# A change to a kernel

A Trainium2 kernel in raw Bass. Each change is traced through the code before it is run; then its result is given, and at the end why.

## The inputs

The reference program's inputs, by name, type and shape:

~~~text
L0_attn_a_x: float32 [16, 256, 128]
L0_attn_a_w_qkv: float32 [384, 128]
L0_attn_a_b_qkv: float32 [384]
L0_attn_a_w_out: float32 [128, 128]
L0_attn_a_b_out: float32 [128]
L0_attn_a_omega: float32 [2, 16, 8, 32]
L0_attn_a_quad_nodes: float32 [2]
L0_attn_a_quad_weights: float32 [2]
L0_attn_b_ln_g: float32 [128]
L0_attn_b_ln_b: float32 [128]
L0_attn_b_in_proj_w: float32 [512, 128]
L0_attn_b_conv_w: float32 [256, 1, 4]
L0_attn_b_conv_b: float32 [256]
L0_attn_b_x_proj_w: float32 [40, 256]
L0_attn_b_dt_proj_w: float32 [256, 8]
L0_attn_b_dt_proj_b: float32 [256]
L0_attn_b_A_log: float32 [256, 16]
L0_attn_b_D: float32 [256]
L0_attn_b_out_proj_w: float32 [128, 256]
L0_attn_b_glu_w: float32 [256, 128]
L0_attn_b_glu_b: float32 [256]
L0_ffn_w_gate: float32 [352, 128]
L0_ffn_w_up: float32 [352, 128]
L0_ffn_w_down: float32 [128, 352]
~~~

## The kernel

This version passes the check below. Parts that the changes do not touch are left out, as marked.

~~~python
from contextlib import ExitStack
import concourse.bass as bass
from concourse import mybir
ALU = mybir.AluOpType
ACT = mybir.ActivationFunctionType
AXIS = mybir.AxisListType
F32 = mybir.dt.float32
BF16 = mybir.dt.bfloat16
U32 = mybir.dt.uint32
P = 128
C = 128
BATCH, SEQ = 16, 256
SEQS = 2
TILES = SEQS * SEQ // P
TOK = SEQS * SEQ
GROUPS = BATCH // SEQS
HEADS, HD = 16, 8
NODES, FEAT = 2, 32
PAIRS = HEADS // 2
PH = NODES * FEAT
CHUNKS = SEQ // P
HID = 352
FP4_BLOCK = 16
HCH = [(0, 128), (128, 128), (256, 96)]
INNER, STATES, TAPS, RANK = 256, 16, 4, 8
DT = INNER // P
SLOTS = SEQS * PAIRS
PARTS = 3
BC = 2 * STATES
LN_EPS = 1e-5
EXP_LOW, EXP_HIGH = 2.0611536224385579e-09, 4.8516519540979028e+08
EXPONENT = 0x7F800000
ROUND = 1.5 * 2.0 ** 22
assert SLOTS == STATES
class Group:
    def __init__(self, register, offset):
        self.register, self.offset = register, offset
    def times(self, factor, plus):
        constant = self.offset * factor + plus
        return constant if self.register is None else self.register * factor + constant
class Events:
    def __init__(self, sem, per_group, unit):
        self.sem, self.per_group, self.unit = sem, per_group, unit
    def at(self, group, n):
        return group.times(self.per_group * self.unit, (2 * self.per_group + n) * self.unit)
def build(nc, x_in, w_qkv_t, b_qkv, w_out_t, b_out, omega_t, nodes, weights, ln_g, ln_b, in_w,
# ... lines 47 to 49 left out
    def sb(name, shape, dtype=F32):
        return ctx.enter_context(nc.sbuf_tensor(name, shape, dtype))
    def sem(name):
        return ctx.enter_context(nc.semaphore(name))
    every_event = []
    def events(name, per_group, unit=1):
        e = Events(sem(name), per_group, unit)
        every_event.append(e)
        return e
    with ctx:
        bank = ctx.enter_context(nc.psum_tensor("bank", [P, 8, 512], F32))
# ... lines 61 to 63 left out
        spread = sb("spread", [PARTS * BC, BC, P], BF16)
        minus_half = sb("minus_half", [P, P])
        plus_half = sb("plus_half", [P, 1])
        wqkv = sb("wqkv", [P, 3 * C])
# ... lines 68 to 96 left out
        xab = sb("xab", [P, TILES, C])
# ... lines 98 to 100 left out
        qk_sq = sb("qk_sq", [P, TILES, 2 * C])
        rnorm = sb("rnorm", [P, TILES * 2 * HEADS])
        vext = sb("vext", [P, TILES, HEADS, HD + 1])
        znt = sb("znt", [P, SEQS, 2, SEQ])
# ... lines 105 to 152 left out
            def __init__(self, name):
                self.stats = sb(name + "_stats", [P, TILES, 6])
                self.mean_var = sb(name + "_mv", [P, TILES, 2])
                self.rstd = sb(name + "_rstd", [P, TILES])
                self.counted = events(name + "_counted", 1)
                self.var = events(name + "_var", 1)
                self.eps = events(name + "_eps", 1)
                self.dev = events(name + "_rstd_ready", 1)
                self.normed = events(name + "_normed", TILES)
        class Quant:
            def __init__(self, name, n):
                self.n, self.blocks = n, n // FP4_BLOCK
                self.scale = sb(name + "_scale", [P, self.blocks])
                self.inv = sb(name + "_inv", [P, self.blocks])
                self.rounded = sb(name + "_rounded", [P, n])
                self.magic = magic[:, 0:n]
        class Ffn:
            def __init__(self, name):
                self.norm = Norm(name + "_ln")
                self.xq = sb(name + "_xq", [P, TILES * C])
                self.xqt = sb(name + "_xqt", [P, TOK])
                self.quant_x = Quant(name + "_qx", TILES * C)
                self.tanh = sb(name + "_tanh", [P, 2, HID])
                self.h = sb(name + "_h", [P, 2, HID])
                self.hq = sb(name + "_hq", [P, 2, HID])
                self.ht = sb(name + "_ht", [P, 2, 3, P])
                self.quant_h = Quant(name + "_qh", 2 * HID)
                self.steps = events(name + "_vector_steps", 7 + 2 * 8)
                self.x_rounded = events(name + "_x_rounded", 1)
                self.xq_done = events(name + "_xq", 1)
                self.xt_ps = events(name + "_xt_in_psum", 1)
                self.xt = events(name + "_xt", 1)
                self.gu_ps = events(name + "_gate_up_in_psum", 2)
                self.tanh_done = events(name + "_tanh", 2)
                self.gu_used = events(name + "_gate_up_used", 2)
                self.h_rounded = events(name + "_h_rounded", 2)
                self.hq_done = events(name + "_hq", 2)
                self.ht_ps = events(name + "_ht_in_psum", 2)
                self.ht_done = events(name + "_ht", 2)
                self.down_ps = events(name + "_down_in_psum", 1)
                self.result = events(name + "_result", 1)
        norm_a = Norm("a_ln")
        norm_o = Norm("b_outer_ln")
        norm_i = Norm("b_inner_ln")
        ffn_a = Ffn("a_ffn")
        ffn_b = Ffn("b_ffn")
        x_loaded = events("x_loaded", 1, 16)
        stored = events("stored", 1, 16)
        residual = events("a_residual_plus_bias", 1)
        xnt_ps = events("a_xnt_in_psum", 1)
        xnt = events("a_xnt", 1)
        qkv_ps = events("a_qkv_in_psum", TILES)
        qk_done = events("a_qk_biased", TILES)
        v_done = events("a_v_biased", TILES)
        squared = events("a_squared", TILES)
        sumsq = events("a_sum_of_squares", 1)
        sumsq_max = events("a_sum_guarded", 1)
        rnorm_done = events("a_rnorm", 1)
        zn_done = events("a_zn", SEQS)
        znt_ps = events("a_znt_in_psum", SEQS)
        znt_done = events("a_znt", SEQS)
        proj_ps = events("a_proj_in_psum", SLOTS)
        exp_done = events("a_exp", SLOTS)
        sq_done = events("a_proj_squared", SLOTS)
        clipped = events("a_exp_clipped", SLOTS)
        feat_done = events("a_features", SLOTS)
        s_ps = events("a_scores_in_psum", SLOTS)
        s_diag_done = events("a_scores_masked", SLOTS)
        s_cross_done = events("a_scores_cross", SLOTS)
        ctx_ps = events("a_context_in_psum", SLOTS)
        den_steps = events("a_denominator_steps", 2 * SEQS)
        att_done = events("a_attention", SEQS)
        att_t_ps = events("a_attention_t_in_psum", 1)
        att_t_done = events("a_attention_t", 1)
        proj_out_ps = events("a_out_proj_in_psum", 1)
        x1_done = events("a_x1", 1)
        x2_done = ffn_a.result
        xskip_done = events("b_x_plus_skip", 1)
        xnt_b_ps = events("b_xnt_in_psum", 1)
        xnt_b_done = events("b_xnt", 1)
        conv_ps = events("b_conv_in_psum", DT)
        half_x_done = events("b_half_x", DT)
        tanh_x_done = events("b_tanh_x", DT)
        u_done = events("b_u", DT)
        z_ps = events("b_z_in_psum", DT)
        tanh_z_done = events("b_tanh_z", DT)
        silu_z_done = events("b_silu_z", DT)
        xdbl_ps = events("b_x_dbl_in_psum", 1)
        rank_done = events("b_rank_rows", 1)
        hi_done = events("b_bc_high", 1)
        rest1_done = events("b_bc_rest", 1)
        mid_done = events("b_bc_middle", 1)
        mid2_done = events("b_bc_middle_below", 1)
        rest2_done = events("b_bc_rest_of_rest", 1)
        parts_done = events("b_bc_parts", 1)
        dt_ps = events("b_dt_in_psum", DT)
        dt_abs_done = events("b_dt_abs", DT)
        dt_pos_done = events("b_dt_positive", DT)
        dt_exp_done = events("b_dt_exp", 1)
        dt_log_done = events("b_dt_log", 1)
        dt_done = events("b_dt", 1)
        dtu_done = events("b_dtu", 1)
        bc_ps = events("b_bc_spread_in_psum", STATES)
        decay_done = events("b_decay", STATES)
        c_row_done = events("b_c_row", STATES)
        drive_done = events("b_drive", STATES)
        state_done = events("b_state", STATES)
        read_done = events("b_read_out", STATES)
        y_ps = events("b_y_in_psum", STATES)
        y_skip_done = events("b_y_plus_skip", DT)
        y_done = events("b_y", 1)
        mix_ps = events("b_mix_in_psum", 1)
        gelu_done = events("b_gelu", 1)
# ... lines 266 to 273 left out
        def tiles_of(dram, group):
            start = group.times(TILES, 0)
            rows = dram[start:start + TILES] if group.register is None else dram[bass.ds(start, TILES)]
            return rows.rearrange("j p c -> p j c")
        def turns(engine, body):
            body(Group(None, 0), Group(None, -1), True, False)
            with engine.Fori(1, GROUPS) as i:
                body(Group(i, 0), Group(i, -1), True, True)
            body(Group(None, GROUPS), Group(None, GROUPS - 1), False, True)
        carried = sem("waits_carried")
        def carry_wait(engine):
            engine.sem_inc(carried, 1)
        block = ctx.enter_context(nc.Block())
        @block.sync
        def _(sp):
            def load(dst, src):
                sp.dma_start(dst, src).then_inc(loaded, 16)
                loaded_n[0] += 16
# ... lines 292 to 329 left out
            def body(ga, gb, with_a, with_b):
                if with_a:
                    sp.wait_ge(norm_a.normed.sem, norm_a.normed.at(ga, 0))
                    carry_wait(sp)
                    sp.wait_ge(residual.sem, residual.at(ga, 0))
                    carry_wait(sp)
                    sp.dma_start(xa[:], tiles_of(x_tiles, ga)).then_inc(x_loaded.sem, 16)
                if with_b:
                    sp.wait_ge(ffn_b.result.sem, ffn_b.result.at(gb, 1))
                    carry_wait(sp)
                    sp.dma_start(tiles_of(out_tiles, gb), x4[:]).then_inc(stored.sem, 16)
            turns(sp, body)
            sp.wait_ge(stored.sem, stored.at(Group(None, GROUPS), 0))
        @block.gpsimd
        def _(pool):
            n = 0
            for tile, value in ((ident, 0.0), (causal, 1.0), (stack_id, 0.0), (minus_half, -0.5),
                                (plus_half, 0.5)):
                pool.memset(tile[:], value).then_inc(built, 1)
# ... lines 349 to 358 left out
            n += 2
            for k in range(PARTS):
                pool.affine_select(out=stack_id[:], in_=stack_id[:], compare_op=ALU.not_equal,
                                   fill=1.0, base=-BC * k, pattern=[[-1, BC]],
                                   channel_multiplier=1).then_inc(built, 1)
                n += 1
                pool.wait_ge(built, n)
            pool.tensor_copy(spread[:], stack_id[:].unsqueeze(2).broadcast_to([PARTS * BC, BC, P])
                             ).then_inc(built, 1)
            n += 1
            pool.wait_ge(loaded, loaded_n[0])
            pool.tensor_scalar(root2s[:], node[:], 0.0, 2.0, ALU.max, ALU.mult).then_inc(built, 1)
            pool.tensor_scalar(minus_s[:], node[:], -1.0, 0.0, ALU.mult, ALU.add).then_inc(built, 1)
            pool.tensor_scalar(scale_f[:], scale_f[:], 0.0, 1.0, ALU.max, ALU.mult).then_inc(
                built, 1)
            n += 3
            pool.wait_ge(built, n)
            pool.tensor_tensor(root2s[:], root2s[:], plus_half[:], ALU.pow).then_inc(built, 1)
            pool.tensor_tensor(scale_f[:], scale_f[:], plus_half[:], ALU.pow).then_inc(built, 1)
            n += 2
            pool.wait_ge(built, n)
            pool.tensor_scalar(scale_f[:], scale_f[:], 1.0 / FEAT, 0.0, ALU.mult, ALU.add
                               ).then_inc(built, 1)
            n += 1
            assert n == BUILT
            pool.wait_ge(built, n)
            def deviation(norm, group):
                pool.wait_ge(norm.var.sem, norm.var.at(group, 1))
                carry_wait(pool)
                pool.tensor_scalar(norm.rstd[:], norm.mean_var[:, :, 1], LN_EPS, 1.0,
                                               ALU.add, ALU.mult).then_inc(norm.eps.sem, 1)
                pool.wait_ge(norm.eps.sem, norm.eps.at(group, 1))
                pool.tensor_tensor(norm.rstd[:], norm.rstd[:], minus_half[:, 0:TILES],
                                               ALU.pow).then_inc(norm.dev.sem, 1)
            def scale_hidden(f, group, pair):
                q = f.quant_h
                pool.wait_ge(f.h_rounded.sem, f.h_rounded.at(group, pair + 1))
                pool.wait_ge(f.ht_ps.sem, f.ht_ps.at(group, pair))
                pool.tensor_tensor(
                    blocks(f.hq[:].rearrange("p t n -> p (t n)")),
                    blocks(q.rounded[:]), across(q.scale[:], q.blocks), ALU.mult).then_inc(
                        f.hq_done.sem, 1)
            def body(ga, gb, with_a, with_b):
                if with_a:
                    deviation(norm_a, ga)
                    pool.wait_ge(x_loaded.sem, x_loaded.at(ga, 1))
                    pool.tensor_tensor(
                        xab[:], xa[:], bout[:].unsqueeze(1).broadcast_to([P, TILES, C]), ALU.add).then_inc(
                            residual.sem, 1)
                if with_b:
                    deviation(norm_o, gb)
                    pool.wait_ge(norm_o.normed.sem, norm_o.normed.at(gb, TILES))
                    pool.tensor_tensor(xskip[:], x2[:], skip[:], ALU.add).then_inc(
                        xskip_done.sem, 1)
                    deviation(norm_i, gb)
                if with_a:
                    pool.wait_ge(sumsq.sem, sumsq.at(ga, 1))
                    carry_wait(pool)
                    pool.tensor_scalar(rnorm[:], rnorm[:], 1e-24, 1.0, ALU.max,
                                                    ALU.mult).then_inc(sumsq_max.sem, 1)
                    pool.wait_ge(sumsq_max.sem, sumsq_max.at(ga, 1))
                    pool.tensor_tensor(rnorm[:], rnorm[:], minus_half[:], ALU.pow).then_inc(
                        rnorm_done.sem, 1)
                if with_b:
                    pool.wait_ge(dt_log_done.sem, dt_log_done.at(gb, 1))
                    pool.wait_ge(dt_pos_done.sem, dt_pos_done.at(gb, DT))
                    pool.tensor_tensor(dt[:], dt_abs[:], dt_pos[:], ALU.add).then_inc(
                        dt_done.sem, 1)
                    pool.wait_ge(dt_done.sem, dt_done.at(gb, 1))
                    pool.wait_ge(u_done.sem, u_done.at(gb, DT))
                    pool.tensor_tensor(dtu[:], dt[:], u[:], ALU.mult).then_inc(dtu_done.sem, 1)
                    for s in range(STATES):
                        pool.wait_ge(state_done.sem, state_done.at(gb, s + 1))
                        pool.wait_ge(c_row_done.sem, c_row_done.at(gb, s + 1))
                        pool.wait_ge(y_ps.sem, y_ps.at(gb, s - 1))
                        pool.tensor_tensor(
                            read[:, s % 2], state[:, s % 2],
                            c_row[:, s % 2].unsqueeze(1).broadcast_to([P, DT, TOK]), ALU.mult).then_inc(
                                read_done.sem, 1)
                    pool.wait_ge(y_skip_done.sem, y_skip_done.at(gb, DT))
                    pool.wait_ge(silu_z_done.sem, silu_z_done.at(gb, DT))
                    pool.tensor_tensor(y[:], y[:], silu_z[:], ALU.mult).then_inc(y_done.sem, 1)
                if with_a:
                    deviation(ffn_a.norm, ga)
                if with_b:
                    deviation(ffn_b.norm, gb)
                for pair in range(2):
                    if with_a:
                        scale_hidden(ffn_a, ga, pair)
                    if with_b:
                        scale_hidden(ffn_b, gb, pair)
            turns(pool, body)
        @block.scalar
        def _(act):
            act.wait_ge(loaded, loaded_n[0])
            act.activation(neg_a[:], neg_a[:], ACT.Exp).then_inc(exp_a, 1)
            act.wait_ge(turned, 1)
            act.activation(wgate[:], bank[:, 0, 0:HID], ACT.Copy).then_inc(copied, 1)
            act.activation(wup[:], bank[:, 1, 0:HID], ACT.Copy).then_inc(copied, 1)
            act.activation(wdown[:, 0:2], bank[:, 2, 0:2 * P].rearrange("p (k c) -> p k c", c=P),
                           ACT.Copy, scale=0.5).then_inc(copied, 1)
            act.activation(wdown[0:96, 2], bank[0:96, 2, 2 * P:3 * P], ACT.Copy, scale=0.5
                           ).then_inc(copied, 1)
            for k in range(DT):
                act.activation(taps_t[:, k], bank[:, 3 + k].rearrange("p (t c) -> p t c", c=P),
                               ACT.Copy).then_inc(copied, 1)
            def features_in(ga, s):
                act.wait_ge(proj_ps.sem, proj_ps.at(ga, s + 1))
                act.wait_ge(feat_done.sem, feat_done.at(ga, s - 1))
                act.activation(expf[:, s % 2], bank[:, 0], ACT.Exp,
                                           bias=minus_s[:], scale=root2s[:]).then_inc(
                                               exp_done.sem, 1)
                act.activation(sqf[:, s % 2], bank[:, 0], ACT.Square).then_inc(sq_done.sem, 1)
            def decay_in(gb, s):
                if s == 0:
                    act.wait_ge(dt_done.sem, dt_done.at(gb, 1))
                act.wait_ge(state_done.sem, state_done.at(gb, s - 1))
                for k in range(DT):
                    last = act.activation(
                        decay[:, s % 2, k, :, 1:],
                        dt[:, k].rearrange("p (b t) -> p b t", b=SEQS)[:, :, 1:], ACT.Exp,
                        scale=neg_a[:, k, s:s + 1])
                last.then_inc(decay_done.sem, 1)
            def c_out(gb, s):
                act.wait_ge(bc_ps.sem, bc_ps.at(gb, s + 1))
                act.wait_ge(read_done.sem, read_done.at(gb, s - 1))
                act.activation(c_row[:, s % 2], bank[:, 5], ACT.Copy).then_inc(c_row_done.sem, 1)
            def cross(ga, s):
                act.wait_ge(s_diag_done.sem, s_diag_done.at(ga, s + 1))
                act.wait_ge(ctx_ps.sem, ctx_ps.at(ga, s - 1))
                act.activation(
                    s_cross[:, s % 2], bank[:, 1:3, CHUNKS * P:(CHUNKS + 1) * P], ACT.Copy).then_inc(
                        s_cross_done.sem, 1)
            def ffn_tanh(f, group, pair):
                act.wait_ge(f.gu_ps.sem, f.gu_ps.at(group, pair + 1))
                act.wait_ge(f.gu_used.sem, f.gu_used.at(group, pair))
                act.activation(f.tanh[:], bank[:, 0:2, 0:HID], ACT.Tanh, scale=0.5).then_inc(
                    f.tanh_done.sem, 1)
            def ffn_ht(f, group, pair):
                act.wait_ge(f.ht_ps.sem, f.ht_ps.at(group, pair + 1))
                act.activation(f.ht[:, :, 0:2],
                               bank[:, 4:6, 0:2 * P].rearrange("p b (k t) -> p b k t", t=P), ACT.Copy)
                act.activation(f.ht[0:96, :, 2], bank[0:96, 4:6, 2 * P:3 * P], ACT.Copy).then_inc(
                    f.ht_done.sem, 1)
            def body(ga, gb, with_a, with_b):
                if with_a:
                    act.wait_ge(xnt_ps.sem, xnt_ps.at(ga, 1))
                    act.activation(xnt_a[:], bank[:, 0], ACT.Copy).then_inc(xnt.sem, 1)
                if with_b:
                    act.wait_ge(xnt_b_ps.sem, xnt_b_ps.at(gb, 1))
                    act.activation(
                        xnt_b[:, :, TAPS - 1:], bank[:, 5].rearrange("p (b t) -> p b t", b=SEQS),
                        ACT.Identity, scale=lng[:], bias=lnb[:]).then_inc(xnt_b_done.sem, 1)
                if with_a:
                    for t in range(TILES):
                        act.wait_ge(qk_done.sem, qk_done.at(ga, t + 1))
                        act.activation(qk_sq[:, t], qk[:, t], ACT.Square).then_inc(squared.sem, 1)
                if with_b:
                    for k in range(DT):
                        act.wait_ge(conv_ps.sem, conv_ps.at(gb, k + 1))
                        act.activation(half_x[:, k], bank[:, 6 + k], ACT.Identity,
                                                      scale=0.5, bias=convb[:, k:k + 1]).then_inc(
                                                          half_x_done.sem, 1)
                        act.activation(tanh_x[:, k], bank[:, 6 + k], ACT.Tanh,
                                                      scale=0.5, bias=convb[:, k:k + 1]).then_inc(
                                                          tanh_x_done.sem, 1)
                    for k in range(DT):
                        act.wait_ge(z_ps.sem, z_ps.at(gb, k + 1))
                        act.activation(tanh_z[:, k], bank[:, 5 + k], ACT.Tanh,
                                                      scale=0.5).then_inc(tanh_z_done.sem, 1)
                if with_a:
                    for b in range(SEQS):
                        act.wait_ge(znt_ps.sem, znt_ps.at(ga, b + 1))
                        act.activation(
                            znt[:, b], bank[:, b].rearrange("p (k t) -> p k t", k=2), ACT.Copy).then_inc(
                                znt_done.sem, 1)
                    features_in(ga, 0)
                if with_b:
                    act.wait_ge(xdbl_ps.sem, xdbl_ps.at(gb, 1))
                    act.activation(rank[96:96 + RANK], bank[96:96 + RANK, 7],
                                                ACT.Copy).then_inc(rank_done.sem, 1)
                    act.activation(bc_parts[:], bank[0:96, 7], ACT.Copy).then_inc(hi_done.sem, 1)
                    act.wait_ge(rest1_done.sem, rest1_done.at(gb, 1))
                    act.activation(bc_parts[32:64], bc_rest[32:64], ACT.Copy).then_inc(
                        mid_done.sem, 1)
                    act.activation(bc_parts[64:96], bc_rest[64:96], ACT.Copy).then_inc(
                        mid2_done.sem, 1)
                    act.wait_ge(rest2_done.sem, rest2_done.at(gb, 1))
                    act.activation(bc_parts[64:96], bc_rest[64:96], ACT.Copy).then_inc(
                        parts_done.sem, 1)
                    for k in range(DT):
                        act.wait_ge(dt_ps.sem, dt_ps.at(gb, k + 1))
                        act.activation(dt_abs[:, k], bank[:, 5 + k], ACT.Abs,
                                                      bias=bdt[:, k:k + 1]).then_inc(
                                                          dt_abs_done.sem, 1)
                    act.wait_ge(dt_abs_done.sem, dt_abs_done.at(gb, DT))
                    act.activation(dt_abs[:], dt_abs[:], ACT.Exp, scale=-1.0).then_inc(
                        dt_exp_done.sem, 1)
                    act.wait_ge(dt_exp_done.sem, dt_exp_done.at(gb, 1))
                    act.activation(dt_abs[:], dt_abs[:], ACT.Ln, bias=1.0).then_inc(
                        dt_log_done.sem, 1)
                    decay_in(gb, 0)
                    c_out(gb, 0)
                for s in range(SLOTS):
                    if s + 1 < SLOTS:
                        if with_a:
                            features_in(ga, s + 1)
                        if with_b:
                            decay_in(gb, s + 1)
                            c_out(gb, s + 1)
                    if with_a:
                        cross(ga, s)
                if with_a:
                    act.wait_ge(att_t_ps.sem, att_t_ps.at(ga, 1))
                    act.activation(att_t[:], bank[:, 0], ACT.Copy).then_inc(att_t_done.sem, 1)
                if with_b:
                    act.wait_ge(mix_ps.sem, mix_ps.at(gb, 1))
                    act.activation(mix_t[:], bank[:, 4], ACT.Gelu).then_inc(gelu_done.sem, 1)
                    act.wait_ge(glu_ps.sem, glu_ps.at(gb, 1))
                    act.activation(gate_t[:], bank[:, 6], ACT.Tanh, scale=0.5,
                                                     bias=bglu[:, 1:2]).then_inc(
                                                         gate_tanh_done.sem, 1)
# ... lines 581 to 602 left out
        def _(dve):
            n = 0
            def step(instruction):
                nonlocal n
                n += 1
                instruction.then_inc(derived, 1)
                dve.wait_ge(derived, n)
# ... lines 610 to 615 left out
            nb = (6 * P + HID) // FP4_BLOCK
            scale, inv = wscale[:, :, 0], wscale[:, :, 1]
            step(dve.tensor_reduce(scale, blocks(wq), AXIS.X, ALU.max, apply_absolute_value=True))
            step(dve.tensor_scalar(scale, scale, 1.0 / 6.0, 1e-12, ALU.mult, ALU.max))
            step(dve.reciprocal(inv, scale))
            step(dve.tensor_tensor(blocks(wq), blocks(wq), across(inv, nb), ALU.mult))
            step(dve.tensor_scalar(wround.bitcast(U32), wq.bitcast(U32), EXPONENT, None,
                                   ALU.bitwise_and))
            step(dve.tensor_scalar(wround, wround, 1.0, ROUND, ALU.max, ALU.mult))
            step(dve.tensor_tensor(wq, wq, wround, ALU.add))
            step(dve.tensor_tensor(wq, wq, wround, ALU.subtract))
            step(dve.tensor_tensor(blocks(wq), blocks(wq), across(scale, nb), ALU.mult))
            for k in range(DT):
                for t in range(TAPS):
                    step(dve.tensor_scalar(taps[:, k, t], win[:, k], convw[:, k, t:t + 1], None,
                                           ALU.mult))
            assert n == DERIVED
            dve.tensor_scalar(convb[:], convb[:], 0.5, None, ALU.mult).then_inc(scaled, 1)
            dve.tensor_scalar(wmix[:], wmix[:], 0.5, None, ALU.mult).then_inc(scaled, 1)
            dve.tensor_scalar(bglu[:, 1:2], bglu[:, 1:2], 0.5, None, ALU.mult).then_inc(scaled, 1)
            dve.wait_ge(exp_a, 1)
            dve.tensor_scalar(neg_a[:], neg_a[:], -1.0, None, ALU.mult).then_inc(scaled, 1)
            dve.wait_ge(built, BUILT)
            def statistics(norm, group, src):
                for t in range(TILES):
                    last = dve.bn_stats(norm.stats[:, t], src[:, t])
                last.then_inc(norm.counted.sem, 1)
                dve.wait_ge(norm.counted.sem, norm.counted.at(group, 1))
                carry_wait(dve)
                for t in range(TILES):
                    last = dve.bn_aggr(norm.mean_var[:, t], norm.stats[:, t])
                last.then_inc(norm.var.sem, 1)
            def normalise(norm, group, src, dst):
                dve.wait_ge(norm.dev.sem, norm.dev.at(group, 1))
                for t in range(TILES):
                    dve.tensor_scalar(
                        dst[:, t], src[:, t], norm.mean_var[:, t, 0:1], norm.rstd[:, t:t + 1],
                        ALU.subtract, ALU.mult).then_inc(norm.normed.sem, 1)
            def round_fp4(f, group, q, values, guard, n):
                step = f.steps
                dve.tensor_reduce(q.scale[:], blocks(values), AXIS.X, ALU.max,
                                  apply_absolute_value=True).then_inc(step.sem, 1)
                dve.wait_ge(step.sem, step.at(group, n + 1))
                dve.tensor_scalar(q.scale[:], q.scale[:], 1.0 / 6.0, guard, ALU.mult, ALU.max
                                  ).then_inc(step.sem, 1)
                dve.wait_ge(step.sem, step.at(group, n + 2))
                dve.reciprocal(q.inv[:], q.scale[:]).then_inc(step.sem, 1)
                dve.wait_ge(step.sem, step.at(group, n + 3))
                dve.tensor_tensor(blocks(values), blocks(values), across(q.inv[:], q.blocks),
                                  ALU.mult).then_inc(step.sem, 1)
                dve.wait_ge(step.sem, step.at(group, n + 4))
                dve.tensor_scalar(q.magic.bitcast(U32), values.bitcast(U32), EXPONENT, None,
                                  ALU.bitwise_and).then_inc(step.sem, 1)
                dve.wait_ge(step.sem, step.at(group, n + 5))
                dve.tensor_scalar(q.magic, q.magic, 1.0, ROUND, ALU.max, ALU.mult
                                  ).then_inc(step.sem, 1)
                dve.wait_ge(step.sem, step.at(group, n + 6))
# ... lines 673 to 675 left out
            def ffn_input(f, group):
                norm = f.norm
                dve.wait_ge(norm.normed.sem, norm.normed.at(group, TILES))
                q = f.quant_x
                round_fp4(f, group, q, f.xq[:], 1e-12, 0).then_inc(f.x_rounded.sem, 1)
                dve.wait_ge(f.x_rounded.sem, f.x_rounded.at(group, 1))
                dve.tensor_tensor(blocks(f.xq[:]), blocks(q.rounded[:]),
                                                across(q.scale[:], q.blocks), ALU.mult).then_inc(
                                                    f.xq_done.sem, 1)
            def hidden(f, group, pair):
                dve.wait_ge(f.tanh_done.sem, f.tanh_done.at(group, pair + 1))
                dve.scalar_tensor_tensor(f.h[:], f.tanh[:], 1.0, bank[:, 0:2, 0:HID], ALU.add,
                                         ALU.mult).then_inc(f.steps.sem, 1)
                dve.wait_ge(f.steps.sem, f.steps.at(group, 7 + 8 * pair + 1))
                dve.tensor_tensor(f.h[:], f.h[:], bank[:, 2:4, 0:HID], ALU.mult).then_inc(
                    f.gu_used.sem, 1)
                dve.wait_ge(f.gu_used.sem, f.gu_used.at(group, pair + 1))
                dve.wait_ge(f.hq_done.sem, f.hq_done.at(group, pair))
                round_fp4(f, group, f.quant_h,
                                         f.h[:].rearrange("p t n -> p (t n)"), 2e-12, 8 + 8 * pair).then_inc(
                                             f.h_rounded.sem, 1)
            def ffn_result(f, group, x_src, dst, n_bank):
                dve.wait_ge(f.down_ps.sem, f.down_ps.at(group, 1))
                dve.tensor_tensor(
                    dst[:], bank[:, n_bank].rearrange("p (t c) -> p t c", c=C), x_src[:], ALU.add).then_inc(
                        f.result.sem, 1)
            def features(ga, s):
                dve.wait_ge(exp_done.sem, exp_done.at(ga, s + 1))
                dve.tensor_scalar(expf[:, s % 2], expf[:, s % 2], EXP_LOW, EXP_HIGH,
                                             ALU.max, ALU.min).then_inc(clipped.sem, 1)
                dve.wait_ge(clipped.sem, clipped.at(ga, s + 1))
                dve.wait_ge(sq_done.sem, sq_done.at(ga, s + 1))
                dve.wait_ge(s_ps.sem, s_ps.at(ga, s - 1))
                dve.scalar_tensor_tensor(feat[:, s % 2], expf[:, s % 2], scale_f[:],
                                                      sqf[:, s % 2], ALU.mult, ALU.mult).then_inc(
                                                          feat_done.sem, 1)
            def drive(gb, s):
                dve.wait_ge(bc_ps.sem, bc_ps.at(gb, s + 1))
                dve.wait_ge(read_done.sem, read_done.at(gb, s - 1))
                dve.tensor_tensor(
                    state[:, s % 2], dtu[:], bank[:, 4].unsqueeze(1).broadcast_to([P, DT, TOK]),
                    ALU.mult).then_inc(drive_done.sem, 1)
            def scan(gb, s):
                dve.wait_ge(decay_done.sem, decay_done.at(gb, s + 1))
                dve.wait_ge(drive_done.sem, drive_done.at(gb, s + 1))
                dve.tensor_tensor_scan(
                    state[:, s % 2].rearrange("p k t -> p (k t)"),
                    decay[:, s % 2].rearrange("p k b t -> p (k b t)"),
                    state[:, s % 2].rearrange("p k t -> p (k t)"), 0.0, ALU.mult, ALU.add).then_inc(
                        state_done.sem, 1)
            def mask(ga, s):
                dve.wait_ge(s_ps.sem, s_ps.at(ga, s + 1))
                dve.wait_ge(ctx_ps.sem, ctx_ps.at(ga, s - 1))
                dve.tensor_tensor(
                    s_diag[:, s % 2].rearrange("p (h k) t -> p h k t", h=2),
                    bank[:, 1:3, 0:CHUNKS * P].rearrange("p h (k t) -> p h k t", t=P),
                    causal[:].unsqueeze(1).unsqueeze(1).broadcast_to([P, 2, CHUNKS, P]), ALU.mult).then_inc(
                        s_diag_done.sem, 1)
            def attention_out(ga, b):
                dve.wait_ge(ctx_ps.sem, ctx_ps.at(ga, PAIRS * (b + 1)))
                o = bank[:, 3, 0:CHUNKS * HEADS * (HD + 1)].rearrange("p (h e) -> p h e", e=HD + 1)
                dve.tensor_scalar(rden[:], o[:, :, HD], 1e-6, None, ALU.max
                                  ).then_inc(den_steps.sem, 1)
                dve.wait_ge(den_steps.sem, den_steps.at(ga, 2 * b + 1))
                dve.reciprocal(rden[:], rden[:]).then_inc(den_steps.sem, 1)
                dve.wait_ge(den_steps.sem, den_steps.at(ga, 2 * b + 2))
                dve.tensor_tensor(
                    att[:, CHUNKS * b:CHUNKS * (b + 1)].rearrange("p k (h d) -> p (k h) d", d=HD),
                    o[:, :, 0:HD], rden[:].unsqueeze(2).broadcast_to([P, CHUNKS * HEADS, HD]),
                    ALU.mult).then_inc(att_done.sem, 1)
            def body(ga, gb, with_a, with_b):
                if with_a:
                    dve.wait_ge(x_loaded.sem, x_loaded.at(ga, 1))
                    statistics(norm_a, ga, xa)
                if with_b:
                    dve.wait_ge(x2_done.sem, x2_done.at(gb, 1))
                    statistics(norm_o, gb, x2)
                if with_a:
                    normalise(norm_a, ga, xa, xn_a)
                if with_b:
                    normalise(norm_o, gb, x2, skip)
                    dve.wait_ge(norm_o.normed.sem, norm_o.normed.at(gb, TILES))
                    statistics(norm_i, gb, skip)
                    normalise(norm_i, gb, skip, xn_b)
                if with_a:
                    for t in range(TILES):
                        dve.wait_ge(qkv_ps.sem, qkv_ps.at(ga, t + 1))
                        dve.tensor_tensor(qk[:, t], bank[:, 1 + t, 0:2 * C],
                                                     bqkv[:, 0:2 * C], ALU.add).then_inc(
                                                         qk_done.sem, 1)
                        dve.tensor_tensor(
                            vext[:, t, :, 0:HD],
                            bank[:, 1 + t, 2 * C:3 * C].rearrange("p (h d) -> p h d", d=HD),
                            bqkv[:, 2 * C:].rearrange("p (h d) -> p h d", d=HD), ALU.add).then_inc(
                                v_done.sem, 1)
                    dve.wait_ge(squared.sem, squared.at(ga, TILES))
                    dve.tensor_reduce(
                        rnorm[:], qk_sq[:].rearrange("p t (h d) -> p (t h) d", d=HD), AXIS.X,
                        ALU.add).then_inc(sumsq.sem, 1)
                if with_b:
                    for k in range(DT):
                        dve.wait_ge(half_x_done.sem, half_x_done.at(gb, k + 1))
                        dve.wait_ge(tanh_x_done.sem, tanh_x_done.at(gb, k + 1))
                        dve.scalar_tensor_tensor(u[:, k], tanh_x[:, k], 1.0,
                                                           half_x[:, k], ALU.add, ALU.mult).then_inc(
                                                               u_done.sem, 1)
                if with_a:
                    dve.wait_ge(rnorm_done.sem, rnorm_done.at(ga, 1))
                    dve.wait_ge(qk_done.sem, qk_done.at(ga, TILES))
                    for b in range(SEQS):
                        rows = slice(CHUNKS * b, CHUNKS * (b + 1))
                        cols = slice(CHUNKS * 2 * HEADS * b, CHUNKS * 2 * HEADS * (b + 1))
                        v = qk[:, rows].rearrange("p t (h d) -> p (t h) d", d=HD)
                        dve.tensor_tensor(
                            v, v, rnorm[:, cols].unsqueeze(2).broadcast_to(
                                [P, CHUNKS * 2 * HEADS, HD]), ALU.mult).then_inc(zn_done.sem, 1)
                if with_b:
                    for k in range(DT):
                        dve.wait_ge(tanh_z_done.sem, tanh_z_done.at(gb, k + 1))
                        dve.scalar_tensor_tensor(
                            silu_z[:, k], tanh_z[:, k], 1.0, bank[:, 5 + k], ALU.add, ALU.mult).then_inc(
                                silu_z_done.sem, 1)
                    dve.wait_ge(hi_done.sem, hi_done.at(gb, 1))
                    dve.tensor_tensor(bc_rest[:], bank[0:96, 7], bc_parts[:],
                                                    ALU.subtract).then_inc(rest1_done.sem, 1)
                    dve.wait_ge(mid2_done.sem, mid2_done.at(gb, 1))
                    dve.wait_ge(rest1_done.sem, rest1_done.at(gb, 1))
                    dve.tensor_tensor(bc_rest[64:96], bc_rest[64:96],
                                                    bc_parts[64:96], ALU.subtract).then_inc(
                                                        rest2_done.sem, 1)
                    for k in range(DT):
                        dve.wait_ge(dt_abs_done.sem, dt_abs_done.at(gb, k + 1))
                        dve.tensor_scalar(dt_pos[:, k], bank[:, 5 + k],
                                                         bdt[:, k:k + 1], 0.0, ALU.add, ALU.max).then_inc(
                                                             dt_pos_done.sem, 1)
                if with_a:
                    features(ga, 0)
                if with_b:
                    dve.wait_ge(dtu_done.sem, dtu_done.at(gb, 1))
                    drive(gb, 0)
                    scan(gb, 0)
                for s in range(SLOTS):
                    if s + 1 < SLOTS:
                        if with_a:
                            features(ga, s + 1)
                        if with_b:
                            drive(gb, s + 1)
                    if with_a:
                        mask(ga, s)
                        if s % PAIRS == 0 and s > 0:
                            attention_out(ga, s // PAIRS - 1)
                    if with_b and s + 1 < SLOTS:
                        scan(gb, s + 1)
                if with_a:
                    attention_out(ga, SEQS - 1)
                if with_b:
                    dve.wait_ge(y_ps.sem, y_ps.at(gb, STATES))
                    for k in range(DT):
                        dve.scalar_tensor_tensor(
                            y[:, k], u[:, k], dskip[:, k:k + 1], bank[:, 6 + k], ALU.mult,
                            ALU.add).then_inc(y_skip_done.sem, 1)
                if with_a:
                    dve.wait_ge(proj_out_ps.sem, proj_out_ps.at(ga, 1))
                    dve.tensor_tensor(
                        x1[:], bank[:, 1].rearrange("p (t c) -> p t c", c=C), xab[:], ALU.add).then_inc(
                            x1_done.sem, 1)
                    dve.wait_ge(x1_done.sem, x1_done.at(ga, 1))
                    statistics(ffn_a.norm, ga, x1)
                    normalise(ffn_a.norm, ga, x1,
                              ffn_a.xq[:].rearrange("p (t c) -> p t c", c=C))
                if with_b:
                    dve.wait_ge(gate_tanh_done.sem, gate_tanh_done.at(gb, 1))
                    dve.tensor_scalar(gate_t[:], gate_t[:], 0.5, 0.5, ALU.mult,
                                                   ALU.add).then_inc(gate_done.sem, 1)
                    dve.wait_ge(gate_done.sem, gate_done.at(gb, 1))
                    dve.scalar_tensor_tensor(glu_t[:], bank[:, 5], bglu[:, 0:1],
                                                         gate_t[:], ALU.add, ALU.mult).then_inc(
                                                             glu_done.sem, 1)
                if with_a:
                    ffn_input(ffn_a, ga)
                if with_b:
                    dve.wait_ge(glu_tok_ps.sem, glu_tok_ps.at(gb, 1))
                    dve.tensor_tensor(
                        x3[:], bank[:, 7].rearrange("p (t c) -> p t c", c=C), xskip[:], ALU.add).then_inc(
                            x3_done.sem, 1)
                    dve.wait_ge(x3_done.sem, x3_done.at(gb, 1))
                    statistics(ffn_b.norm, gb, x3)
                    normalise(ffn_b.norm, gb, x3,
                              ffn_b.xq[:].rearrange("p (t c) -> p t c", c=C))
                    ffn_input(ffn_b, gb)
                for pair in range(2):
                    if with_a:
                        hidden(ffn_a, ga, pair)
                    if with_b:
                        hidden(ffn_b, gb, pair)
                if with_a:
                    dve.wait_ge(xskip_done.sem, xskip_done.at(ga, -1))
                    ffn_result(ffn_a, ga, x1, x2, 6)
                if with_b:
                    dve.wait_ge(stored.sem, stored.at(gb, 0))
                    ffn_result(ffn_b, gb, x3, x4, 7)
            turns(dve, body)
        @block.tensor
        def _(pe):
            pe.wait_ge(built, BUILT)
            pe.wait_ge(derived, DERIVED)
            for w in range(2):
                for k, (c0, size) in enumerate(HCH):
                    pe.transpose(bank[:, w, c0:c0 + size],
                                 wnat[0:size, (3 * w + k) * P:(3 * w + k + 1) * P],
                                 ident[0:size, 0:size])
            for k, (c0, size) in enumerate(HCH):
                pe.transpose(bank[0:size, 2, k * P:(k + 1) * P],
                             wnat[:, 6 * P + c0:6 * P + c0 + size], ident[:])
            for k in range(DT):
                for t in range(TAPS):
                    mm = pe.transpose(bank[:, 3 + k, t * P:(t + 1) * P], taps[:, k, t], ident[:])
            mm.then_inc(turned, 1)
            pe.wait_ge(copied, 4 + DT)
            pe.wait_ge(scaled, 4)
            def transpose_tiles(dst, src):
                for t in range(TILES):
                    last = pe.transpose(dst[:, t * P:(t + 1) * P], src[:, t], ident[:])
                return last
            def project(ga, s):
                b, j = divmod(s, PAIRS)
                pe.wait_ge(znt_done.sem, znt_done.at(ga, b + 1))
                if s == 0:
                    pe.wait_ge(znt_done.sem, znt_done.at(ga, SEQS))
                else:
                    pe.wait_ge(sq_done.sem, sq_done.at(ga, s))
                rows = slice(32 * (j // 2), 32 * (j // 2 + 1))
                pe.matmul(bank[:, 0], omega[rows, j % 2], znt[rows, b], start=True,
                                     stop=True).then_inc(proj_ps.sem, 1)
# ... lines 910 to 941 left out
            def spread_bc(gb, s):
                pe.wait_ge(drive_done.sem, drive_done.at(gb, s))
                pe.wait_ge(c_row_done.sem, c_row_done.at(gb, s))
                pe.matmul(bank[:, 4], spread[:, s], bc_parts[:], start=True, stop=True)
                pe.matmul(bank[:, 5], spread[:, STATES + s], bc_parts[:], start=True,
                                   stop=True).then_inc(bc_ps.sem, 1)
            def sum_states(gb, s):
                pe.wait_ge(read_done.sem, read_done.at(gb, s + 1))
                for k in range(DT):
                    last = pe.matmul(bank[:, 6 + k], ident[:], read[:, s % 2, k],
                                     start=(s == 0), stop=(s == STATES - 1))
                last.then_inc(y_ps.sem, 1)
            def gate_up(f, group, pair):
                for t in range(2):
                    tile = f.xqt[:, (2 * pair + t) * P:(2 * pair + t + 1) * P]
                    pe.matmul(bank[:, t, 0:HID], tile, wgate[:], start=True, stop=True)
                    last = pe.matmul(bank[:, 2 + t, 0:HID], tile, wup[:], start=True, stop=True)
                last.then_inc(f.gu_ps.sem, 1)
            def hidden_t(f, group, pair):
                pe.wait_ge(f.hq_done.sem, f.hq_done.at(group, pair + 1))
                for t in range(2):
                    for k, (c0, size) in enumerate(HCH):
                        last = pe.transpose(bank[0:size, 4 + t, k * P:(k + 1) * P],
                                            f.hq[:, t, c0:c0 + size], ident[:])
                last.then_inc(f.ht_ps.sem, 1)
            def down(f, group, pair, n_bank):
                pe.wait_ge(f.ht_done.sem, f.ht_done.at(group, pair + 1))
                for t in range(2):
                    tile = 2 * pair + t
                    for k, (c0, size) in enumerate(HCH):
                        last = pe.matmul(bank[:, n_bank, tile * C:(tile + 1) * C],
                                         f.ht[0:size, t, k], wdown[0:size, k],
                                         start=(k == 0), stop=(k == 2))
                if pair == 1:
                    last.then_inc(f.down_ps.sem, 1)
# ... lines 977 to 1124 left out
def blocks(values):
    return values.rearrange("p (b e) -> p b e", e=FP4_BLOCK)
def across(scales, n):
    return scales.unsqueeze(2).broadcast_to([P, n, FP4_BLOCK])
BUILT = 8 + 2 + 3 + 1 + 3 + 2 + 1
DERIVED = 9 + DT * TAPS
def kernel(**inputs):
# ... lines 1132 to 1136 left out
    A, B, F = "L0_attn_a_", "L0_attn_b_", "L0_ffn_"
    def columns(v):
        return v.reshape(-1, P).T
# ... lines 1140 to 1167 left out
    for name, value in layout.items():
        value = np.ascontiguousarray(value)
        arrays[name + "_dram"] = value
        args.append(nc.dram_tensor(name + "_dram", value.shape, mybir.dt.from_np(value.dtype),
                                   kind="ExternalInput").ap())
    args.append(nc.dram_tensor("out_dram", (BATCH, SEQ, C), F32, kind="ExternalOutput").ap())
# ... lines 1174 to 1176 left out
~~~

## The check

Each version is built for the chip and then run in the instruction-level simulator with its race detector on. The run must end, and the outputs must be finite and agree with the reference within bounds. A version can fail by a data race, a semaphore race, a deadlock, NaN or inf, wrong values, a read of memory that it has not written, or a refusal by the build. The simulator fills memory that was never written with NaN and refuses most reads of bytes that still belong to an earlier tile.

## Change 1, to the kernel above

~~~diff
--- before.py
+++ after.py
@@ -207,6 +207,7 @@
         squared = events("a_squared", TILES)
         sumsq = events("a_sum_of_squares", 1)
         sumsq_max = events("a_sum_guarded", 1)
+        norm_log = events("a_log_of_sum", 1)
         rnorm_done = events("a_rnorm", 1)
         zn_done = events("a_zn", SEQS)
         znt_ps = events("a_znt_in_psum", SEQS)
@@ -411,14 +412,6 @@
                     pool.tensor_tensor(xskip[:], x2[:], skip[:], ALU.add).then_inc(
                         xskip_done.sem, 1)
                     deviation(norm_i, gb)
-                if with_a:
-                    pool.wait_ge(sumsq.sem, sumsq.at(ga, 1))
-                    carry_wait(pool)
-                    pool.tensor_scalar(rnorm[:], rnorm[:], 1e-24, 1.0, ALU.max,
-                                                    ALU.mult).then_inc(sumsq_max.sem, 1)
-                    pool.wait_ge(sumsq_max.sem, sumsq_max.at(ga, 1))
-                    pool.tensor_tensor(rnorm[:], rnorm[:], minus_half[:], ALU.pow).then_inc(
-                        rnorm_done.sem, 1)
                 if with_b:
                     pool.wait_ge(dt_log_done.sem, dt_log_done.at(gb, 1))
                     pool.wait_ge(dt_pos_done.sem, dt_pos_done.at(gb, DT))
@@ -513,6 +506,12 @@
                     for t in range(TILES):
                         act.wait_ge(qk_done.sem, qk_done.at(ga, t + 1))
                         act.activation(qk_sq[:, t], qk[:, t], ACT.Square).then_inc(squared.sem, 1)
+                if with_a:
+                    act.wait_ge(sumsq_max.sem, sumsq_max.at(ga, 1))
+                    act.activation(rnorm[:], rnorm[:], ACT.Ln).then_inc(norm_log.sem, 1)
+                    act.wait_ge(norm_log.sem, norm_log.at(ga, 1))
+                    act.activation(rnorm[:], rnorm[:], ACT.Exp, scale=-0.5).then_inc(
+                        rnorm_done.sem, 1)
                 if with_b:
                     for k in range(DT):
                         act.wait_ge(conv_ps.sem, conv_ps.at(gb, k + 1))
@@ -772,6 +771,9 @@
                     dve.tensor_reduce(
                         rnorm[:], qk_sq[:].rearrange("p t (h d) -> p (t h) d", d=HD), AXIS.X,
                         ALU.add).then_inc(sumsq.sem, 1)
+                    dve.wait_ge(sumsq.sem, sumsq.at(ga, 1))
+                    dve.tensor_scalar(rnorm[:], rnorm[:], 1e-24, None, ALU.max).then_inc(
+                        sumsq_max.sem, 1)
                 if with_b:
                     for k in range(DT):
                         dve.wait_ge(half_x_done.sem, half_x_done.at(gb, k + 1))
@@ -836,6 +838,7 @@
                             ALU.add).then_inc(y_skip_done.sem, 1)
                 if with_a:
                     dve.wait_ge(proj_out_ps.sem, proj_out_ps.at(ga, 1))
+                    dve.wait_ge(residual.sem, residual.at(ga, 1))
                     dve.tensor_tensor(
                         x1[:], bank[:, 1].rearrange("p (t c) -> p t c", c=C), xab[:], ALU.add).then_inc(
                             x1_done.sem, 1)
~~~

### Trace

1. The diff, hunk by hunk.
 - Hunk 1 creates `norm_log = events("a_log_of_sum", 1)`, one more semaphore.
 - Hunk 2 removes the Pool block: the `sumsq` wait, `carry_wait(pool)`, the in-place max on `rnorm`, the `sumsq_max` wait, and the `pow` that raised `rnorm_done`.
 - Hunk 3 adds to ScalarE, after the squares and before the `conv_ps` waits, a `sumsq_max` wait, Ln of `rnorm`, a `norm_log` wait, and Exp with scale -0.5 that raises `rnorm_done`.
 - Hunk 4 adds to VectorE, after the reduce into `rnorm`, a `sumsq` wait and a max with 1e-24 that raises `sumsq_max`.
 - Hunk 5 adds a VectorE wait on `residual` before the read of `xab`.
 - No buffer, PSUM bank or shape changes.

2. Hunk 1, counts. `at(group, n)` with `per_group` 1 and unit 1 gives group + 2 + n. For group 0, `norm_log.at(ga, 1)` is 3; for group 3 it is 6; for group 7, the last with part A, it is 10. One Ln per group raises it once. The bias of 2 belongs to every event, and `events` appends the new one to `every_event` like the rest. The lines that apply the bias (in 292 to 329) are left out. `sumsq`, `sumsq_max` and `rnorm_done` still get one increment per group. Per group, each now has a single incrementing engine: VectorE, VectorE and ScalarE.
 Semaphores: five per Norm over five Norms is 25, fourteen per Ffn over two is 28, and the printed A and B events are under 80 more. With the set-up semaphores this is below the 256 on the core, of which some are reserved.

3. Hunks 3 and 4, the data chain for group 0. VectorE waits `squared.at(ga, TILES)`, that is 2*4 + 4 = 12. It reduces `qk_sq` into `rnorm` [128, 4*2*16 = 128] and raises `sumsq` to 3. It waits for 3, writes the max in place, and raises `sumsq_max` to 3. ScalarE waits for 3, runs Ln in place, raises `norm_log` to 3, waits for it, runs Exp, and raises `rnorm_done` to 3. VectorE's scaling of `qk` waits `rnorm_done.at(ga, 1)` = 3.
 Every in-place read after write has its own semaphore wait, including the same-engine pairs. The Vector engine page warns that the pipeline drain alone does not make such pairs safe, and these two waits answer that warning.

4. Is `rnorm` safe across groups? In group 3 the reduce overwrites values that VectorE itself read while scaling `qk` in group 2. Both zn instructions raise `zn_done`, and their data must travel through PE and ScalarE's `znt`, then `projected` slots and `features`, before VectorE reaches the next group. The last ScalarE write of `rnorm` in group 2 was already waited for through `rnorm_done`. ScalarE's Ln in group 3 waits for `sumsq_max`, raised after all of this. The same chain holds at group 7.
 A correction of wording: the slots are those of `project`, whose `proj_ps` leads to `features`.

5. Can the new ScalarE wait close a cycle? ScalarE stops at `sumsq_max` before `half_x`, `tanh_x` and `tanh_z`. VectorE needs, up to the max: `norm_a`, `norm_o` and `norm_i` statistics with deviations from Pool, then `qkv_ps`, then `squared`. The first wait of VectorE on `half_x_done` comes after the max.
 PE could matter, and its body is left out. However, ScalarE already waits for `qk_done.at(ga, 4)` before any conv work, so all four qkv tiles must be reachable without ScalarE's conv work. Beyond `qk_done` the new wait asks only for `squared`, raised by ScalarE just above it, and two VectorE instructions. The chain therefore ends. On the first trip (no part B) the order is squares, Ln, Exp, `znt`; VectorE's zn waits only for Exp and its own `qk_done`. On the last trip the added lines are skipped by `with_a`.

6. Hunk 2, the waits that left with the block. VectorE used `rnorm_done` from Pool, which came after Pool's write of `xab` in Pool's program. That edge is now gone, because `rnorm_done` comes from ScalarE. Does the x1 add race with Pool's write of `xab`? Hunk 5 answers: `dve.wait_ge(residual.sem, residual.at(ga, 1))` waits for 3 in group 0, 6 in group 3, 10 in group 7, and the increment sits on the very instruction that writes `xab`.
 In the other direction, Pool overwrites `xab` for group 4 only after `deviation(norm_a, ga)`, whose `norm_a.var` is raised by VectorE in the later trip, after the x1 add and its `x1_done` wait.

7. The other Pool writes that VectorE reads. `xskip` is written before the removed block and read at x3. Pool raises `dtu_done` later in its stream, after waits on its own `dt_done`, and VectorE waits for `dtu_done` before the scan and x3. The final trip has no `rnorm` block in either version, so x3 there never leaned on it. `norm.rstd` tiles are each covered by `norm.dev`. The read of `x2` by Pool is closed by `xskip_done.at(ga, -1)` before `ffn_result`.

8. What Pool lost by not seeing `sumsq`. Its next writes are `dt` and `dtu`. `dtu` was read by VectorE's `drive` of the previous group; Pool waits `dt_pos_done.at(gb, DT)`, raised by VectorE later in the same trip than `sumsq`. `dt` was read by ScalarE's decay of the previous group; `dt_log_done` comes from ScalarE after those. In the first trip Pool passes from `residual` to `deviation(ffn_a.norm, ga)`, which waits its own `var` with its own carry. `read`, `y` and `hq` each have waits of their own. No printed line waits on `carried`, so one increment fewer there starves nothing.

9. Operands and values. Ln and Exp on ScalarE read and write SBUF fp32; both are legal and used elsewhere (`dt_abs`). The max with second op None is a form VectorE already uses. The guard keeps the input at or above 1e-24, a normal fp32, so Ln gives at lowest about -55.3 and Exp(27.6) about 1e12: finite. exp(-0.5 ln v) is v to the power -0.5, the value that `pow` with `minus_half` gave. The table errors the ScalarE page states, some hundred ULP, are about 1e-5 relative. They could flip a rare FP4 rounding later, which is the only numeric doubt.

10. Weighing. Every removed edge has a printed replacement, no cycle forms, and counts agree at groups 0, 3 and 7. The riskiest new access is the VectorE read of `xab`, closed by the `residual` wait directly before it. The remaining doubt is numeric tolerance and the unseen PE body. The forecast is that the version passes.

Verdict before the run: it passes the check (chance of passing: 91 in 100).

### Result

The version passed the check.

## Why change 1 passed

A near version failed with a data race:

~~~text
RaceCondition: Single-core race (core 0)
READ(xab) without proper synchronization with prior op WRITE(xab) which is Pool instruction #28, but this READ is only synchronized with Pool instructions through #27.
Prior Instruction I-313 :  PL TensorTensor wait:S[x_loaded]>=48 out=[dt.float32@xab_set:[[512, 128], [1, 512]]] in=[dt.float32@xa_set:[[512, 128], [1, 512]], dt.float32@bout_set:[[128, 128], [0, 4], [1, 128]]] op=AluOpType.add  update:S[a_residual_plus_bias]++1
[cut]
~~~

From that version to this one:

~~~diff
--- before.py
+++ after.py
@@ -413,6 +413,4 @@
                         xskip_done.sem, 1)
                     deviation(norm_i, gb)
-                if with_a:
-                    pass
                 if with_b:
                     pool.wait_ge(dt_log_done.sem, dt_log_done.at(gb, 1))
@@ -841,4 +839,5 @@
                 if with_a:
                     dve.wait_ge(proj_out_ps.sem, proj_out_ps.at(ga, 1))
+                    dve.wait_ge(residual.sem, residual.at(ga, 1))
                     dve.tensor_tensor(
                         x1[:], bank[:, 1].rearrange("p (t c) -> p t c", c=C), xab[:], ALU.add).then_inc(
~~~

The weak place is the read of `xab` in the x1 add. In the kernel before the change, VectorE waited on `rnorm_done`, raised by Pool after its `xab` write, so that wait also covered the write. The change makes ScalarE raise `rnorm_done`, and the edge from Pool goes with the removed block. `dve.wait_ge(residual.sem, residual.at(ga, 1))` puts one back: its increment sits on the `xab` write itself.

The near version lacks that line. Its message names Pool instruction #28, I-313, as the write, and says the read was synchronised with Pool only through #27, likely the `pow` of `deviation(norm_a, ga)`, which VectorE meets through `norm.dev`. The printed `S[x_loaded]>=48` is (2 + 0 + 1) * 16, so the instruction belongs to group 0. That trip has no part B; later trips wait on Pool's `dtu_done` before x1, which comes after the `xab` write in Pool's stream.

The rule, from code and message: a wait whose increment moves to another engine no longer orders the first engine's other writes, unless a chain of waits still reaches them. The `rnorm` chain itself holds through `sumsq`, `sumsq_max`, `norm_log` and `rnorm_done`.

On a chip. No chip run of this version is shown, and a pass in the simulator leaves that open.

The trace in hindsight. The forecast was right, and step 6 decided it: it names the lost `rnorm_done` edge and the `residual` wait that replaces it.

Step 7 is false where it says "The read of `x2` by Pool is closed by `xskip_done.at(ga, -1)`". That value is ga + 1, while the `xskip` add of group ga - 1 raises the count to ga + 2, so the wait covers only group ga - 2. What closes it is `norm_i.dev`, raised by Pool after that add and awaited by VectorE in `normalise`.

Step 5's "two VectorE instructions" leaves out the last `vext` add, queued between the last `qk_done` and the reduce: three.

Steps 2 and 5 touched left-out lines. The pass settles step 9's tolerance doubt and the unseen PE body, for the simulator.

To carry over. When work moves off an engine, list every buffer that engine wrote before the removed semaphore increment, and check, the first loop trip included, that each later reader on another engine still has a wait reaching that write.
